# A change to a kernel

A Trainium2 kernel in raw Bass. Each change is traced through the code before it is run; then its result is given, and at the end why.

## The inputs

The reference program's inputs, by name, type and shape:

~~~text
x: float32 [4, 512, 512]
cond_2048: float32 [4, 512]
pos_BxS: int32 [4, 512]
mask_1x1xSxS_ff0: float32 [1, 1, 512, 512]
L0_cond_Wqkv: float32 [1536, 512]
L0_cond_q_bias: float32 [512]
L0_cond_v_bias: float32 [512]
L0_cond_scale_mul_log: float32 [1, 16, 1, 1]
L0_cond_Wproj: float32 [512, 512]
L0_cond_bproj: float32 [512]
L0_cond_Wada: float32 [3072, 512]
L0_cond_bada: float32 [3072]
L0_cond_Wfc1: float32 [2048, 512]
L0_cond_bfc1: float32 [2048]
L0_cond_Wfc2: float32 [512, 2048]
L0_cond_bfc2: float32 [512]
L1_cond_W_ada: float32 [1024, 512]
L1_cond_b_ada: float32 [1024]
L1_cond_Wq: float32 [512, 512]
L1_cond_Wkd: float32 [128, 512]
L1_cond_Wku: float32 [128, 128]
L1_cond_Wvu: float32 [128, 128]
L1_cond_Wo: float32 [512, 512]
L2_cond_ln1_w: float32 [512]
L2_cond_ln1_tw: float32 [512, 512]
L2_cond_ln2_w: float32 [512]
L2_cond_ln2_tw: float32 [512, 512]
L2_cond_Wq: float32 [512, 512]
L2_cond_Wk: float32 [64, 512]
L2_cond_Wv: float32 [64, 512]
L2_cond_Wo: float32 [512, 512]
L2_cond_Wg: float32 [2048, 512]
L2_cond_Wu: float32 [2048, 512]
L2_cond_Wd: float32 [512, 2048]
L3_cond_W1: float32 [8, 64, 256]
L3_cond_b1: float32 [8, 256]
L3_cond_W2: float32 [8, 256, 64]
L3_cond_b2: float32 [8, 64]
L3_cond_emb_W: float32 [512, 1024]
L3_cond_emb_b: float32 [1024]
L3_cond_ln_g: float32 [512]
L3_cond_ln_b: float32 [512]
L3_cond_out_W: float32 [512, 512]
L3_cond_out_b: float32 [512]
~~~

## The kernel

This version passes the check below. Parts that the changes do not touch are left out, as marked.

~~~python
from contextlib import ExitStack
import numpy as np
import concourse.bass as bass
from concourse import mybir
F32 = mybir.dt.float32
F32R = mybir.dt.float32r
I32 = mybir.dt.int32
ALU = mybir.AluOpType
ACT = mybir.ActivationFunctionType
AX = mybir.AxisListType
P = 128
B, T, C = 4, 512, 512
NT = T // P
# ... lines 14 to 21 left out
def f32(ap):
    return ap.bitcast(F32)
class Scope:
    def __init__(self, nc, ctx, tag):
        self.nc, self.ctx, self.tag, self.sems = nc, ctx, tag, []
    def sb(self, name, shape, dt=F32):
        return self.ctx.enter_context(self.nc.sbuf_tensor(f"{self.tag}_{name}", shape, dt))
    def ps(self, name, shape, dt=F32):
        return self.ctx.enter_context(self.nc.psum_tensor(f"{self.tag}_{name}", shape, dt))
    def sem(self, name):
        self.sems.append(self.ctx.enter_context(self.nc.semaphore(f"{self.tag}_{name}")))
        return self.sems[-1]
# ... lines 34 to 57 left out
def bcast_rows(ap, n=P):
    return bass.AP(ap.tensor, ap.offset, [[0, n]] + list(ap.ap))
# ... lines 60 to 66 left out
def modulation_bias(v, R, g, ps):
    raw = ps[:, 0:NK * B].rearrange("p (m b) -> p m b", b=B)
    bias = R.mb[:, g, :, None].to_broadcast([P, NK, B])
# ... lines 70 to 74 left out
def condition(nc, R, D):
    with ExitStack() as ctx:
        S = Scope(nc, ctx, "cond")
# ... lines 78 to 86 left out
        w_in = [S.sem(f"w_in{i}") for i in range(RING)]
        small_in, x_in, silu_done, mod_mm, gam_mm = (
            S.sem(n) for n in ("small_in", "x_in", "silu_done", "mod_mm", "gam_mm"))
        mod_read = S.sem("mod_read")
        id_zero, id_done, rows_done, rows_out, tabs = (
            S.sem(n) for n in ("id_zero", "id_done", "rows_done", "rows_out", "tabs"))
        with nc.Block() as block:
            @block.sync
            def _(sp):
# ... lines 96 to 107 left out
                sp.dma_start(D["gam_rows"].rearrange("g b c -> b g c"), grow[:]).then_inc(rows_out, 16)
# ... lines 109 to 111 left out
            def _(pool):
                pool.memset(R.ident[:], 0.0).then_inc(id_zero, 1)
# ... lines 114 to 139 left out
            def _(v):
# ... lines 141 to 148 left out
                for i in range(2):
                    v.wait_ge(gam_mm, i + 1)
                    v.tensor_tensor(grow[:, 2 * i], pg[i][0:B, :], arow[:, i], ALU.add).then_inc(rows_done, 1)
                    v.drain()
                    v.tensor_tensor(grow[:, 2 * i + 1], grow[:, 2 * i], brow[:, i], ALU.mult).then_inc(rows_done, 1)
# ... lines 154 to 159 left out
        self.tag, self.D, self.NG, self.nk, self.eps, self.rms = tag, D, NG, nk, eps, rms
# ... lines 161 to 163 left out
        self.width = (P, WIN, WIN, WIN) if self.local else tuple(P * c for c in chunks_by_tile)
# ... lines 165 to 168 left out
        self.U = NG * NT
        self.NO = 4 * D // P
# ... lines 171 to 178 left out
def attention(nc, R, D, L, scale_g, shift_g):
    U, NG, QW, KW, SW, NO = L.U, L.NG, L.QW, L.KW, L.SW, L.NO
    QKW = QW + KW
    QKV = QW + KW + L.VW
    HD = L.D
    NTILE = 4 * U
    LAG = 6
    AHEAD = 2 if L is L0 else 1
    NP = 8
# ... lines 188 to 192 left out
    GS = 4 * NT
    is0, is1, is2 = L is L0, L is L1, L is L2
# ... lines 195 to 198 left out
    with ExitStack() as ctx:
        S = Scope(nc, ctx, L.tag)
# ... lines 201 to 221 left out
        if not is0:
            kst = S.sb("kst", [P, NT, L.nks, SW], F32R)
        qT = S.sb("qT", [SW, 4, T], F32R)
        kT = S.sb("kT", [SW, 4 if is0 else 2 * L.nks, P + 3 * WIN if is1 else T], F32R)
        V = S.sb("V", [P, VS, NT, L.VW])
        prob = S.sb("prob", [P, NP, T])
        PT = S.sb("PT", [P, 4, T])
        oTh = S.sb("oTh", [P, NK, T], F32R)
        oTl = S.sb("oTl", [P, NK, T], F32R)
        st6 = S.sb("st6", [P, NT, 6])
        mv = S.sb("mv", [P, NT, 2])
        rs4 = S.sb("rs4", [P, 4, NT])
# ... lines 234 to 240 stand in the diff
        beat = S.sb("beat", [P, NP])
# ... lines 242 to 249 stand in the diff
            cosF = S.sb("cosF", [P, NTAB, HD])
            sinS = S.sb("sinS", [P, NTAB, HD])
            rot = S.sb("rot", [P, NT, QKW])
        if is1:
# ... lines 254 to 258 left out
            VF = S.sb("VF", [P, VS, 3, L.VW])
            wmod = S.sb("wmod", [P, 2, NK, C])
            shift = S.sb("shift", [P, NK, B])
            wmod_in = [S.sem(f"wmod_in{i}") for i in range(2)]
            mod_mm, mod_done = S.sem("mod_mm"), S.sem("mod_done")
            GROUPS = (L2_SCALE1, L2_SCALE2, L3_SCALE, L3_SHIFT)
        if is2:
# ... lines 266 to 268 left out
            half = HD // 2
            ang = prob[:, 0, :].rearrange("p (t h) -> p t h", h=half)
            trn = prob[:, 1, :].rearrange("p (t h) -> p t h", h=half)
            red = prob[:, 2, :].rearrange("p (t h) -> p t h", h=half)
            cosr = prob[:, 3, :].rearrange("p (t h) -> p t h", h=half)
        psS = [S.ps(f"psS{i}", [P, 512]) for i in range(NS)]
        psT = [S.ps(f"psT{i}", [P, 512]) for i in range(2)]
        psO = [S.ps(f"psO{i}", [P, 512]) for i in range(NO)]
        psA = [S.ps(f"psA{i}", [P, 512]) for i in range(2)]
        w_in = [S.sem("w_in0"), S.sem("w_in1")]
        w_hi, w_lo, small_in = (S.sem(n) for n in ("w_hi", "w_lo", "small_in"))
# ... lines 280 to 287 stand in the diff
        ck_mm, ckh_done, ckl_done, tab_dve, tab_act, v_mm, v_done = (
            S.sem(n) for n in ("ck_mm", "ckh_done", "ckl_done", "tab_dve", "tab_act", "v_mm", "v_done"))
        chunks = split_chunks(WCOLS)
        WQ = C if is1 else 640
        EARLY = -(-o_wo // WCH)
        STACK_AT = (9, 11, 13, 14) if is0 else (10, 12, 13, 14)
        usual = {2: 0, 4: 1, 6: 2, 9: 3}
        PROJ_AT = {(0, s): 2 * NT + t for s, t in usual.items()}
        PROJ_AT.update({(NG - 1, s): 2 * NT + t for s, t in usual.items()})
# ... lines 297 to 303 stand in the diff
            n = n % NTILE
            return NS - 2 if n == NTILE - 1 and NTILE % NS else n % NS
        def since(n):
            return next(d for d in range(1, NTILE) if s_bank(n - d) == s_bank(n))
        def w3(w, off, n, k):
            return w[:, off + k * n:off + (k + 1) * n]
# ... lines 310 to 315 stand in the diff
                    if g >= 0 and (more or hg + g < NG):
                        todo.append(("proj", hg + g, x))
                if is0 and (more or hg + 1 < NG) and s in V_AT:
                    todo.append(("v", hg + 1, V_AT.index(s)))
                if not is0 and more and hg == NG - 1:
                    if 0 <= s - PROJ0 < NT:
                        todo.append(("proj", NG, s - PROJ0))
                    if 0 <= s - PROJ0 - NT < 2:
                        todo.append(("kv", NG, s - PROJ0 - NT))
                    if is1 and s - PROJ0 - NT == 2:
                        todo.append(("far", NG, 0))
# ... lines 327 to 334 left out
            if hg < NG and (more or hg < NG - 1):
                if not is0 and s == GS - 5:
                    todo += [("k", hg + 1, i) for i in range(L.nks)]
                if s >= GS - 4:
                    todo.append(("q", hg + 1, s - (GS - 4)))
                    if is0:
                        todo.append(("k", hg + 1, s - (GS - 4)))
            return todo
        START = ([("norm", 0, t) for t in range(NT)] + [("proj", 0, t) for t in range(NT)]
                 + ([("ck", 0, 0)] if is1 else [])
                 + ([("v", 0, 0), ("v", 0, 1)] + [("proj", 1, t) for t in range(NT)] if is0 else
                    [("kv", 0, 0), ("kv", 0, 1)] + ([("far", 0, 0)] if is1 else []))
                 + ([] if is0 else [("k", 0, i) for i in range(L.nks)]))
# ... lines 348 to 354 stand in the diff
            return out
        def steps(first, more):
            before = [] if first else [((kind, hg - NG, x), i) for (kind, hg, x), i in banked(first, True, False)[-1]]
            for n, todo in enumerate(banked(first, more, not more)):
                m = n - LAG
                yield n, todo, before, None if (first and m < 0) or m > NTILE + CL else m
                before = todo
        with nc.Block() as block:
            @block.sync
            def _(sp):
                if is0:
                    sp.dma_start(mask[:], D["attn_bias"].rearrange("(t p) k -> p t k", p=P)).then_inc(small_in, 16)
                    sp.dma_start(qb[:], bcast_rows(D["q_bias"])).then_inc(small_in, 16)
# ... lines 368 to 371 left out
                else:
                    sp.dma_start(pos[:], D["pos"]).then_inc(small_in, 16)
                    sp.dma_start(invf[:], bcast_rows(D["inv_freq"])).then_inc(small_in, 16)
                    sp.wait_ge(tab_dve, 3)
                for i, (o, n) in enumerate(chunks):
                    if i >= 2:
                        sp.wait_ge(w_lo, i - 1)
                    sp.dma_start(stage[:, i % 2, 0:n], D[L.tag + "_w"][:, o:o + n]).then_inc(w_in[i % 2], 16)
                if is1:
                    for n, g in enumerate(GROUPS):
                        if n >= 2:
                            sp.wait_ge(mod_mm, n - 1)
                        sp.dma_start(wmod[:, n % 2], D["wmod"][g]).then_inc(wmod_in[n % 2], 16)
                if is0:
# ... lines 386 to 393 stand in the diff
                def norm_transposes(bn, t, ps):
                    pe.wait_ge(xn_done, NT * bn + (t + 1))
                    for k in range(NK):
                        mm = pe.transpose(ps[:, k * P:(k + 1) * P], xn[:, t % XS, k * P:(k + 1) * P], R.ident[:])
# ... lines 398 to 411 left out
                def project(b, hg, t, ps):
                    pe.wait_ge(hT_done, NT * (b + hg // NG) + (t + 1))
                    if is0:
                        c0 = hg % NG * 384
# ... lines 416 to 436 left out
                def project_v(hg, i, ps):
                    c0 = hg % NG * 384 + 256
# ... lines 439 to 445 left out
                def out_projection(bo, t, ps):
                    pe.wait_ge(ol_done, NG * NO * (bo + 1))
# ... lines 448 to 454 left out
                def run(job, i, b, bn, bo):
                    kind, hg, x = job
                    g = b * NG + hg
                    for w in freed[i]:
                        pe.wait_ge(*w)
                    if kind == "norm":
                        norm_transposes(bn, x, psA[i])
                        freed[i] = [(hf_done, NT * bn + (x + 1))]
                    elif kind == "mod":
# ... lines 464 to 469 stand in the diff
                    elif kind == "proj":
                        project(b, hg, x, psA[i])
                        freed[i] = [(raw_done, NRAW * (g if is0 else bn) + (x + 1))]
                    elif kind == "v":
                        project_v(hg, x, psA[i])
                        freed[i] = [(v_done, 2 * g + (x + 1))]
                    elif kind == "kv":
                        project_kv(bn, x, psA[i])
                        freed[i] = [(raw_done, NRAW * bn + (NT + x + 1))]
                    elif kind == "far":
# ... lines 480 to 495 left out
                def scores(b, n, first):
# ... lines 497 to 499 left out
                    if qt == 0:
# ... lines 501 to 503 left out
                        elif j == 0:
                            pe.wait_ge(kT_done, L.nks * (g + 1))
                    if n >= since(n) or not first:
                        pe.wait_ge(min_done, b * NTILE + (n - since(n) + 1))
# ... lines 508 to 511 left out
                    elif is1:
# ... lines 513 to 516 left out
                        mm = pe.matmul(out, q, kT[:, hg % 2 * 2 + 1, 0:w], start=False, stop=True)
                    mm.then_inc(s_done, 1)
                def pT_copied(b, m):
                    u, j = divmod(m, 4)
                    return (pT_act, 3 * U * b + (3 * u + j + 1)) if j < 3 else (pT_dve, U * b + (u + 1))
# ... lines 522 to 528 stand in the diff
                        mm = pe.transpose(psT[m % 2][:, c * P:(c + 1) * P], prob[:, m % NP, k0:k0 + P], R.ident[:])
                    mm.then_inc(pT_mm, 1)
                def weigh(b, u, first):
                    hg, qt = divmod(u % U, NT)
                    pe.wait_ge(*pT_copied(b, 4 * u + 2))
                    pe.wait_ge(*pT_copied(b, 4 * u + 3))
# ... lines 535 to 542 stand in the diff
                            o, row = divmod(j * HD, P)
                            v0 = j * HD if L.nk == 4 else 0
                            if is1 and c == 1:
                                v, rows = VF[0:FAR, hg % VS, qt - 1, :], FAR
                            else:
                                v, rows = V[:, hg % VS, qt if is1 else c, v0:v0 + HD], P
                            mm = pe.matmul(psO[o][row:row + HD, qt * P:(qt + 1) * P],
                                           v, PT[0:rows, j, c * P:(c + 1) * P],
                                           start=(c == 0), stop=(c == nk - 1))
                    mm.then_inc(pv_done, 1)
                def batch(b, first, more):
                    q_k = [(qT_done, 4 * NG * b + 4), (kT_done, L.nks * (NG * b + 1))]
                    freed[0], freed[1] = q_k, q_k
                    for n, todo, _, m in steps(first, more):
                        if m is not None and m % 4 == CL and not (first and m == CL):
                            weigh(b, m // 4 - 1, first)
                        if n + AHEAD < NTILE:
                            scores(b, n + AHEAD, first)
                        elif more and n < NTILE:
                            scores(b + 1, n + AHEAD - NTILE, False)
                        if m is not None and m < NTILE:
                            transposes(b, m, first)
                        for job, i in todo:
                            run(job, i, b, b + 1, b - 1 if n < NTILE else b)
# ... lines 567 to 579 left out
            def _(act):
                def norm_evacuate(bn, t, ps):
                    act.wait_ge(lnT_done, NT * bn + (t + 1))
                    for k in range(NK):
                        bias = R.zero[:] if is2 else mod[:, 1, k:k + 1]
                        op = act.activation(xn[:, t % XS, k * P:(k + 1) * P], ps[:, k * P:(k + 1) * P], ACT.Identity,
                                            bias=bias, scale=mod[:, 0, k:k + 1])
                    op.then_inc(hf_done, 1)
                def raw_copy(b, hg, t, ps, start):
# ... lines 589 to 596 left out
                    if is0:
                        act.activation(raw[:, t, hg % 2, :], ps[:, 0:QKW], ACT.Copy).then_inc(raw_done, 1)
# ... lines 599 to 601 left out
                def kv_copy(b, hg, i, ps, start):
# ... lines 603 to 615 left out
                    act.activation(rawv[:, tt, :], src[:, :, VALL:2 * VALL], ACT.Copy).then_inc(raw_done, 1)
# ... lines 617 to 630 left out
                def v_copy(b, hg):
                    bn = b + (1 if hg == NG else 0)
                    act.wait_ge(raw_done, NRAW * (bn + 1))
                    c0 = hg % NG * HD if is1 else 0
                    if is1:
                        act.activation(VF[0:FAR, hg % VS], farv[0:FAR, :, c0:c0 + HD], ACT.Copy)
                    act.activation(V[:, hg % VS], rawv[:, :, c0:c0 + HD], ACT.Copy).then_inc(v_done, 1)
                def run(job, i, b, bn, start=False):
                    kind, hg, x = job
# ... lines 640 to 645 stand in the diff
                        act.activation(ckh[:], psA[i][:], ACT.Copy).then_inc(ckh_done, 1)
                    elif kind == "proj":
                        raw_copy(b, hg, x, psA[i], start)
                    elif kind == "v":
                        act.wait_ge(v_mm, 2 * g + (x + 1))
                        act.activation(V[:, hg % VS, 2 * x:2 * x + 2, :],
                                       psA[i][:, 0:2 * P].rearrange("p (t c) -> p t c", t=2),
                                       ACT.Copy).then_inc(v_done, 1)
                    elif kind == "kv":
                        kv_copy(b, hg, x, psA[i], start)
                    elif kind == "far":
                        act.wait_ge(proj_done, NRAW * (b + (1 if hg == NG else 0)) + NRAW)
                        act.activation(farv[0:FAR], psA[i][0:FAR, 0:3 * P].rearrange("p (q c) -> p q c", c=P),
                                       ACT.Copy).then_inc(raw_done, 1)
                    elif kind == "k":
                        slot = x if is0 else hg % 2 * L.nks + x
                        act.wait_ge(kT_mm, L.nks * g + (x + 1))
                        if is1:
                            k_copy(slot, psA[i]).then_inc(kT_done, 1)
                        else:
                            act.activation(kT[:, slot, :], psA[i][0:SW, :], ACT.Copy).then_inc(kT_done, 1)
                    elif kind == "q":
                        act.wait_ge(qT_mm, 4 * g + (x + 1))
                        act.activation(qT[:, x, :], psA[i][0:SW, :], ACT.Copy).then_inc(qT_done, 1)
                def exps(b, n):
                    w = L.width[n // 4 % NT]
                    act.wait_ge(min_done, b * NTILE + (n + 1))
                    src = prob[:, n % NP, :]
                    act.activation(prob[:, n % NP, 0:w], src[:, 0:w], ACT.Exp, bias=nmin[:, n % NP:n % NP + 1],
                                   scale=-1.0,
                                   accum_out=ssum[:, n % NP:n % NP + 1]).then_inc(exp_done, 1)
                def pT_copy(b, m, first):
                    u, j = divmod(m, 4)
                    w = P * L.parts[u % NT]
                    act.wait_ge(pT_mm, b * NTILE + (m + 1))
                    if not (first and u == 0):
# ... lines 682 to 692 stand in the diff
                        if copy and (m - CL) % 4 > 0:
                            pT_copy(b, m - CL, first)
                        if n < NTILE:
# ... lines 696 to 702 stand in the diff
                        if not is0 and n % GS == VCP and (n // GS < NG - 1 or more and n // GS == NG - 1):
                            v_copy(b, n // GS + 1)
                if is2:
                    sin3 = sinS[:, :, half:]
                    act.wait_ge(tab_dve, 1)
# ... lines 708 to 710 left out
                def split_hi(some):
                    for i in some:
                        o, n = chunks[i]
                        act.wait_ge(w_in[i % 2], 16 * (i // 2 + 1))
                        act.activation(wh[:, o:o + n], stage[:, i % 2, 0:n], ACT.Copy).then_inc(w_hi, 1)
# ... lines 716 to 729 left out
            def _(v):
# ... lines 731 to 749 left out
                def norm_rows(b, t):
# ... lines 751 to 753 left out
                    else:
                        v.tensor_scalar(xn[:, t % XS, :], R.X[:, b * NT + t, :], mv[:, t, 0:1], rs4[:, 1, t:t + 1],
                                        ALU.subtract, ALU.mult).then_inc(xn_done, 1)
# ... lines 757 to 766 left out
                def head_view(ap, c0, n):
                    return ap[:, :, c0:c0 + n * HD].rearrange("p t (j d) -> p t j d", d=HD)
                def of_group(hg):
                    return raw[:, :, hg % NR, :]
                def qk_squares(b, hg):
                    w_hg = hg % NG
                    v.wait_ge(raw_done, NT * (b * NG + hg + 1))
                    x = of_group(hg)
                    v.tensor_tensor(x[:, :, 0:QW], x[:, :, 0:QW],
                                    qb[:, None, w_hg * P:(w_hg + 1) * P].to_broadcast([P, NT, P]), ALU.add)
# ... lines 777 to 783 stand in the diff
                                    sq.rearrange("p t (j d) -> p t j d", d=HD), AX.X, ALU.add)
                    v.drain()
                    v.tensor_scalar_max(nrm[:, 0, :], nrm[:, 0, :], 1e-24)
                    v.drain()
                    rsqrt_guess(v, *qk_tiles)
                def qk_factors(hg):
                    rsqrt_newton(v, *qk_tiles)
                    w_hg = hg % NG
                    r4 = nrm[:, 1, :].rearrange("p (t j) -> p t j", j=8)
# ... lines 793 to 840 left out
                def stack_k(b, hg, start=False):
                    g = b * NG + hg
                    if not start:
                        v.wait_ge(kT_mm, L.nks * g)
# ... lines 845 to 853 left out
                def run(job, i, b, bn, bo):
                    kind, hg, x = job
                    g = b * NG + hg
                    if kind == "mod":
                        v.wait_ge(mod_mm, x + 1)
                        modulation_bias(v, R, GROUPS[x], psA[i]).then_inc(mod_done, 1)
                        if GROUPS[x] == L3_SHIFT:
                            gain, bias = (R.gb[:, n, :, None].to_broadcast([P, NK, B]) for n in range(2))
# ... lines 862 to 866 left out
                    elif kind == "ck":
# ... lines 868 to 872 left out
                        v.tensor_tensor(ckl[:], psA[i][:], f32(ckh[:]), ALU.subtract).then_inc(ckl_done, 1)
                    elif kind == "out":
                        residual(bo, x, psA[i])
                def minima(b, n, first):
                    qt = n // 4 % NT
                    w = L.width[qt]
                    v.wait_ge(s_done, b * NTILE + (n + 1))
                    if not (first and n < NP):
                        v.wait_ge(pT_mm, b * NTILE + (n - NP + 1))
                    other = mask[:, qt, 0:w] if L.masked else R.zero[:, 0:1].to_broadcast([P, w])
                    v.memset(beat[:, n % NP:n % NP + 1], 0.0)
# ... lines 884 to 893 stand in the diff
                    v.wait_ge(pT_mm, b * NTILE + (m + 1))
# ... lines 895 to 913 stand in the diff
                    else:
                        v.tensor_tensor(x, ps[:], x, ALU.add).then_inc(out_done, 1)
                def prepare(b, s, hg):
                    if is0:
# ... lines 918 to 928 left out
                    else:
                        first_half, second_half, cos, add = (6, 7, 8, 9) if hg == NG else (1, 3, 5, 7)
# ... lines 931 to 942 left out
                def batch(b, first, more):
                    for n, _, todo, m in steps(first, more):
                        hg, s = divmod(n, GS)
                        if m is not None and (m - CL) % 4 == 3 and m - CL < NTILE and not (first and m < CL):
                            pT_copy(b, m - CL, first)
# ... lines 948 to 954 stand in the diff
                            if 1 <= s - NORM0 + 6 <= NT:
                                norm_stats(b + 1, s - NORM0 + 5)
                            if s == NORM0 - 2:
                                norm_guess(b + 1)
                                rsqrt_newton(v, *rs_tiles)
                            if s == NORM0 - 1:
                                rsqrt_newton(v, *rs_tiles)
                                rsqrt_newton(v, *rs_tiles)
                            if s - NORM0 - 2 in NORM_T:
# ... lines 964 to 970 stand in the diff
                    v.drain()
                v.wait_ge(small_in, 16 * NSMALL)
                if is2:
                    rope_angles(v, pos, posf, invf, ang, trn, red, cosr, tab_dve)
# ... lines 975 to 1008 left out
                else:
# ... lines 1010 to 1014 left out
                    for i in range(L.nks):
# ... lines 1016 to 1019 left out
                        run(("k", 0, j), banks[("k", 0, j)], 0, 0, 0)
                batch(0, True, True)
                with v.Fori(1, B - 1) as b:
                    batch(b, False, True)
# ... lines 1024 to 1050 stand in the diff
    c1 = 6.28125
    c2 = float(np.float32(np.round((two_pi - c1) * 2 ** 21) / 2 ** 21))
    c3 = float(np.float32(two_pi - c1 - c2))
    rnd = 12582912.0
    pi = 3.1415925
# ... lines 1056 to 1058 left out
    v.tensor_tensor(ang, posf[:, :, None].to_broadcast([P, n, h]), invf[:, None, :].to_broadcast([P, n, h]), ALU.mult)
# ... lines 1060 to 1073 left out
def mlp(nc, R, D, tag, swiglu, eps, scale_g, shift_g):
    NM = 3 if swiglu else 2
    MW = NK * BLK
    MT = BLK // P
    NBLK = HID // BLK
    BODY = 2 * B
    with ExitStack() as ctx:
        S = Scope(nc, ctx, tag)
# ... lines 1082 to 1094 left out
        if not swiglu:
            b1c = S.sb("b1c", [P, 2 * MT])
            G = S.sb("G", [P, B, C])
            share = S.sb("share", [P, NT, C])
            bG = share
# ... lines 1100 to 1102 left out
            wmod_in, mod_mm = S.sem("wmod_in"), S.sem("mod_mm")
# ... lines 1104 to 1106 left out
        w_in = [S.sem(f"w_in{i}") for i in range(2)]
        w_hi, w_lo, small_in, xn_done, lnT_done, hf_done, hT_done, xg_done = (
            S.sem(n) for n in ("w_hi", "w_lo", "small_in", "xn_done", "lnT_done", "hf_done", "hT_done", "xg_done"))
        up_mm, act_done, hid_done, hh_done, hl_done, y_mm, y_read, x_done = (
            S.sem(n) for n in ("up_mm", "act_done", "hid_done", "hh_done", "hl_done", "y_mm", "y_read", "x_done"))
        def mat(w, par, i, k, n):
            return w[:, par, i, k * n:(k + 1) * n]
        with nc.Block() as block:
            @block.sync
            def _(sp):
                def load(blk, par):
                    sp.dma_start(stage[:, par], D[tag + "_w"][blk]).then_inc(w_in[par], 16)
                if not swiglu:
                    sp.dma_start(b1[:], D["b1"]).then_inc(small_in, 16)
                    for b in range(B):
                        sp.dma_start(G[:, b, :], bcast_rows(D["gam_rows"][2, b])).then_inc(small_in, 16)
                        sp.dma_start(bG[:, b, :], bcast_rows(D["gam_rows"][3, b])).then_inc(small_in, 16)
# ... lines 1124 to 1135 left out
            def _(pe):
# ... lines 1137 to 1144 left out
                def down(s0, s):
                    par, g = divmod(s, B)
                    pe.wait_ge(hl_done, s0 * MT + MT * (s + 1))
                    for t in range(NT):
                        if s > 0:
                            pe.wait_ge(y_read, s0 * NT + (NT * (s - 1) + t + 1))
# ... lines 1151 to 1156 left out
                def body(i, first=False):
                    s0 = i * BODY
# ... lines 1159 to 1173 left out
                def up(s0, s):
                    par, g = divmod(s, B)
                    for m in range(MT):
                        if s > 0:
                            pe.wait_ge(hid_done if swiglu else act_done, s0 * MT + (MT * (s - 1) + m + 1))
# ... lines 1179 to 1198 left out
            def _(act):
                def split_hi(par, m, count):
                    act.wait_ge(w_in[par], count)
                    act.activation(wh[:, par, m, :], stage[:, par, m, :], ACT.Copy).then_inc(w_hi, 1)
                for m in range(NM):
                    split_hi(0, m, 16)
                def norm_evacuate(b):
                    for k in range(NK):
# ... lines 1207 to 1209 left out
                        bias = R.zero[:] if swiglu else R.M[:, shift_g, k, b:b + 1]
# ... lines 1211 to 1216 left out
                def body(i, more, first=False):
# ... lines 1218 to 1221 left out
                    for s in range(BODY):
                        par, g = divmod(s, B)
                        for m in range(MT):
# ... lines 1225 to 1232 left out
                            else:
                                if n >= MT:
                                    act.wait_ge(hl_done, i * (BODY * MT) + (n - MT + 1))
                                act.activation(hid[:, m, :], psG[m][:], ACT.Gelu_apprx_tanh,
                                               bias=b1c[:, par * MT + m:par * MT + m + 1]
# ... lines 1238 to 1254 left out
            def _(v):
# ... lines 1256 to 1274 left out
                def norm_row(b, t):
# ... lines 1276 to 1281 left out
                    else:
                        v.tensor_scalar(xn[:, t, :], x, mv[:, n, 0:1], rs4[:, 1, n:n + 1],
                                        ALU.subtract, ALU.mult).then_inc(xn_done, 1)
# ... lines 1285 to 1299 left out
                def residual(i, s, first=False):
                    g = s % B
                    for t in range(NT):
                        v.wait_ge(y_mm, i * (BODY * NT) + (NT * s + t + 1))
                        if swiglu:
                            x = R.X[:, g * NT + t, :]
                            v.tensor_tensor(x, psY[t][:], x, ALU.add).then_inc(y_read, 1)
                        else:
                            if first and s == 0 and t == 0:
                                v.wait_ge(xg_done, 1)
                            if s > 0:
                                v.wait_ge(x_done, i * (BODY * NT) + (NT * (s - 1) + t + 1))
                            v.tensor_tensor(share[:, t, :], psY[t][:], G[:, g, :], ALU.mult).then_inc(y_read, 1)
                def body(i, more, first=False):
                    for s in range(BODY):
                        par, g = divmod(s, B)
                        for m in range(MT):
                            n = MT * s + m
                            v.wait_ge(act_done, i * (BODY * MT) + (n + 1))
                            if swiglu:
                                if n >= MT:
                                    v.wait_ge(hl_done, i * (BODY * MT) + (n - MT + 1))
                                v.tensor_tensor(hid[:, m, :], gate[:, m, :], psU[m][:],
                                                ALU.mult).then_inc(hid_done, 1)
# ... lines 1324 to 1344 left out
            def _(pool):
# ... lines 1346 to 1350 left out
                if not swiglu:
                    pool.wait_ge(small_in, 16 * (1 + 2 * B))
                    for n in range(B * NT):
# ... lines 1354 to 1358 left out
                        add = pool.tensor_tensor(x, x, bG[:, n // NT, :], ALU.add)
                    add.then_inc(xg_done, 1)
                    pool.drain()
                def add_share(i, s):
                    for t in range(NT):
                        pool.wait_ge(y_read, i * (BODY * NT) + (NT * s + t + 1))
                        x = R.X[:, (s % B) * NT + t, :]
                        pool.tensor_tensor(x, x, share[:, t, :], ALU.add).then_inc(x_done, 1)
# ... lines 1367 to 1379 left out
def experts(nc, R, D):
    E, LAT, FFN = 8, 64, 256
    MT = FFN // P
# ... lines 1383 to 1386 left out
    with ExitStack() as ctx:
        S = Scope(nc, ctx, "l3")
# ... lines 1389 to 1411 left out
        w_in = [S.sem(f"w_in{i}") for i in range(2)]
        w_hi, w_lo, small_in, xs_done, xT_mm, xT_done = (
            S.sem(n) for n in ("w_hi", "w_lo", "small_in", "xs_done", "xT_mm", "xT_done"))
        h_mm, h_done, hh_done, hl_pool, hl_dve, y_mm, yf_done, yf_mm, yn_done = (
            S.sem(n) for n in ("h_mm", "h_done", "hh_done", "hl_pool", "hl_dve", "y_mm", "yf_done", "yf_mm",
                               "yn_done"))
        yT_mm, z_done, zT_done, out_mm, xo_done, out_done, stored = (
            S.sem(n) for n in ("yT_mm", "z_done", "zT_done", "out_mm", "xo_done", "out_done", "stored"))
        chunks = split_chunks(WCOLS)
        with nc.Block() as block:
            @block.sync
            def _(sp):
                sp.dma_start(b1[:], D["l3_b1"]).then_inc(small_in, 16)
                sp.dma_start(b2[:], D["l3_b2"]).then_inc(small_in, 16)
                sp.dma_start(ob[:], bcast_rows(D["l3_ob"])).then_inc(small_in, 16)
# ... lines 1427 to 1430 left out
                for b in range(B):
                    sp.wait_ge(out_done, NT * (b + 1))
                    sp.dma_start(D["out"][b].rearrange("(t p) c -> p t c", p=P),
                                 R.X[:, NT * b:NT * b + NT, :]).then_inc(stored, 16)
                sp.wait_ge(stored, 16 * B)
            @block.tensor
            def _(pe):
# ... lines 1438 to 1453 left out
                def up(b, e):
                    pe.wait_ge(xT_done, b * E + (e + 1))
                    for m in range(MT):
# ... lines 1457 to 1459 left out
                        c0 = e * FFN + m * P
# ... lines 1461 to 1499 left out
                def batch(b, first):
                    turn[0] = 0
                    x_transposes(b)
                    up(b, 0)
                    for e in range(E):
                        if e + 1 < E:
                            up(b, e + 1)
                        down(b, e, first)
                        if e + 1 == HALF and not first:
                            finish(b - 1)
                        if e >= HALF and not first:
                            out_projection(b - 1, [e - HALF])
                    y_transposes(b)
                    ring.clear()
                    if not first:
                        pe.wait_ge(out_done, NT * b)
# ... lines 1516 to 1523 left out
            def _(act):
                turn = [0]
                for i, (o, n) in enumerate(chunks):
                    act.wait_ge(w_in[i % 2], 16 * (i // 2 + 1))
                    act.activation(wh[:, o:o + n], stage[:, i % 2, 0:n], ACT.Copy).then_inc(w_hi, 1)
                def hidden(b, e):
                    for m in range(MT):
# ... lines 1531 to 1534 left out
                        act.activation(hid[:, m, :], psH[m][:], ACT.Gelu, bias=b1[:, n:n + 1]).then_inc(h_done, 1)
                def finish(b):
                    for k in range(NK):
# ... lines 1538 to 1540 left out
                        act.activation(z[:, k % 2, :], psX[turn[0] % 2][:], ACT.Silu,
                                       bias=mod[:, 1, k:k + 1], scale=mod[:, 0, k:k + 1]).then_inc(z_done, 1)
                        turn[0] += 1
                def batch(b, first):
                    turn[0] = 0
                    for e in range(E):
                        act.wait_ge(xT_mm, b * E + (e + 1))
                        act.activation(xT[:, e, :], psX[turn[0] % 2][:], ACT.Copy).then_inc(xT_done, 1)
                        turn[0] += 1
                    hidden(b, 0)
                    for e in range(E):
                        if e + 1 < E:
                            hidden(b, e + 1)
                        if e + 1 == HALF and not first:
                            finish(b - 1)
                            turn[0] += NT
                        if e % 2 == 1:
                            k = e // 2
                            act.wait_ge(y_mm, b * E + (e + 1))
                            act.activation(yf[:, k, :], psY[k][:], ACT.Identity,
                                           bias=b2[:, k:k + 1]).then_inc(yf_done, 1)
# ... lines 1562 to 1568 left out
            def _(v):
# ... lines 1570 to 1592 left out
                def norm_y(b):
# ... lines 1594 to 1605 left out
                    for t in range(NT):
                        v.tensor_scalar(y[:, t, :], psY[t][:], mv[:, t, 0:1], rs4[:, 1, t:t + 1],
                                        ALU.subtract, ALU.mult).then_inc(yn_done, 1)
# ... lines 1609 to 1616 left out
                def residual(b, tiles):
                    v.wait_ge(xo_done, b + 1)
                    for t in tiles:
                        v.wait_ge(out_mm, NT * b + (t + 1))
                        x = R.X[:, bass.ds(b * NT + t, 1), :].rearrange("p o c -> p (o c)")
                        v.tensor_tensor(x, psX[turn[0] % 2][:], x, ALU.add).then_inc(out_done, 1)
                        turn[0] += 1
                def batch(b, first, last=False):
                    turn[0] = E
                    hidden_hi(b, 0, first)
                    for e in range(E):
                        if e + 1 < E:
                            hidden_hi(b, e + 1, first)
                        if e + 1 == HALF and not first:
                            finish(b - 1)
                        if e >= HALF and not first:
                            residual(b - 1, [e - HALF])
                        if e in (1, 2) and not last:
                            x_parts(b + 1, (0, 1) if e == 1 else (2, 3))
                    norm_y(b)
# ... lines 1637 to 1650 left out
            def _(pool):
                pool.wait_ge(small_in, 48)
                with pool.Fori(0, B) as b:
                    for e in range(E):
# ... lines 1655 to 1657 left out
                        if e == 1:
                            for t in range(NT):
                                x = R.X[:, bass.ds(b * NT + t, 1), :].rearrange("p o c -> p (o c)")
                                add = pool.tensor_tensor(x, x, ob[:], ALU.add)
                            add.then_inc(xo_done, 1)
def build(nc, D):
    with ExitStack() as ctx:
        R = Scope(nc, ctx, "res")
        R.X = R.sb("X", [P, B * NT, C])
        R.ident = R.sb("ident", [P, P])
        R.identr = R.sb("identr", [P, P], F32R)
        R.M = R.sb("M", [P, NMOD, NK, B])
        R.cT = R.sb("cT", [P, NK, B])
        R.sc = R.sb("sc", [P, NK, B])
        R.mb = R.sb("mb", [P, NMOD, NK])
        R.gb = R.sb("gb", [P, 2, NK])
        R.smB = R.sb("smB", [P, 16])
        R.vb = R.sb("vb", [P, NK])
        R.zero = R.sb("zero", [P, 1])
# ... lines 1677 to 1752 left out
def kernel(**inputs):
# ... lines 1754 to 1757 left out
    D = {k[3:]: nc.dram_tensor(k, v.shape, mybir.dt.from_np(v.dtype), kind="ExternalInput").ap()
         for k, v in arrays.items()}
    D["gam_rows"] = nc.dram_tensor("gam_rows", (4, B, C), F32, kind="Internal").ap()
    D["out"] = nc.dram_tensor("out", (B, T, C), F32, kind="ExternalOutput").ap()
# ... lines 1762 to 1764 left out
~~~

## The check

Each version is built for the chip and then run in the instruction-level simulator with its race detector on. The run must end, and the outputs must be finite and agree with the reference within bounds. A version can fail by a data race, a semaphore race, a deadlock, NaN or inf, wrong values, a read of memory that it has not written, or a refusal by the build. The simulator fills memory that was never written with NaN and refuses most reads of bytes that still belong to an earlier tile.

## Change 1, to the kernel above

~~~diff
--- before.py
+++ after.py
@@ -234,7 +234,8 @@
         mod = S.sb("mod", [P, 2, NK])
         nmin = S.sb("nmin", [P, NP])
         ssum = S.sb("ssum", [P, NP])
-        rinv = S.sb("rinv", [P, NP])
+        rinv = S.sb("rinv", [P, 2, NO, P])
+        rT = S.sb("rT", [P, NO, T])
         stage = prob[:, 0:8].rearrange("p s t -> p (s t)").rearrange("p (r w) -> p r w", w=WCH)
         if L.masked:
             mask = S.sb("mask", [P, NT, L.width[-1]])
@@ -242,8 +243,7 @@
         if is0:
             qb = S.sb("qb", [P, C])
             G = S.sb("G", [P, C])
-            bG = S.sb("bG", [P, C])
-            nrm = S.sb("nrm", [P, 4, 4 * 8])
+            nrm = S.sb("nrm", [P, 3, 4 * 8])
             sq = xn[:].rearrange("p r c -> p (r c)").rearrange("p (t w) -> p t w", w=QKW)
         if L.rope:
             NTAB = NT if is1 else B * NT
@@ -280,8 +280,9 @@
         xn_done, lnT_done, hf_done, hT_done = (S.sem(n) for n in ("xn_done", "lnT_done", "hf_done", "hT_done"))
         proj_done, raw_done, st_done, kst_done = (S.sem(n) for n in ("proj_done", "raw_done", "st_done", "kst_done"))
         qT_mm, kT_mm, qT_done, kT_done = (S.sem(n) for n in ("qT_mm", "kT_mm", "qT_done", "kT_done"))
-        s_done, min_done, exp_done, rinv_done, p_done = (
-            S.sem(n) for n in ("s_done", "min_done", "exp_done", "rinv_done", "p_done"))
+        s_done, min_done, exp_done, rinv_done = (
+            S.sem(n) for n in ("s_done", "min_done", "exp_done", "rinv_done"))
+        rT_mm, rT_done, on_done = (S.sem(n) for n in ("rT_mm", "rT_done", "on_done"))
         pT_mm, pT_act, pT_dve, pv_done, oh_done, ol_done = (
             S.sem(n) for n in ("pT_mm", "pT_act", "pT_dve", "pv_done", "oh_done", "ol_done"))
         out_mm, out_done, g_in, xg_done = (S.sem(n) for n in ("out_mm", "out_done", "g_in", "xg_done"))
@@ -297,7 +298,8 @@
         PROJ_AT.update({(NG - 2, 10): 2 * NT, (NG - 2, 11): 2 * NT + 1, (NG - 1, 0): NT + 2, (NG - 1, 1): NT + 3})
         V_AT = (7, 8)
         MOD_AT = (21, 22, 36, 37)
-        OUT_AT = (9, 10, 11, 20) if is0 else (12, 13, 14, 15)
+        OUT_AT = (10, 11, 19, 21) if is0 else (12, 13, 14, 15)
+        RT_AT = {9: (0, 0), 2: (-1, 1)}
         NRAW = NT if is0 else NT + 3 if is1 else NT + 2
         NSMALL = 3 if is1 else 2
         def s_bank(n):
@@ -310,6 +312,8 @@
         def jobs(n, first, more):
             hg, s = divmod(n, GS)
             todo = []
+            if s in RT_AT and n <= NTILE + 2 and not (first and n == 2):
+                todo.append(("rT", hg + RT_AT[s][0], RT_AT[s][1]))
             if hg < NG:
                 if is0:
                     g, x = divmod(PROJ_AT.get((hg if hg >= NG - 2 else 0, s), -1), NT)
@@ -348,7 +352,7 @@
         for j in range(4):
             START += [("q", 0, j), ("k", 0, j)] if is0 else [("q", 0, j)]
         def banked(first, more, last):
-            n_, out = 0, []
+            n_, out = int(first), []
             for n in range(NTILE + (OUT_AT[-1] + 2 if last else 0)):
                 out.append([(job, (n_ + i) % 2) for i, job in enumerate(jobs(n, first, more))])
                 n_ += len(out[-1])
@@ -386,8 +390,9 @@
                     for b in range(B):
                         if b > 0:
                             sp.wait_ge(out_done, NT * b)
+                        sp.dma_start(G[:], bcast_rows(D["gam_rows"][1, b])).then_inc(g_in, 16)
+                        sp.wait_ge(xg_done, b + 1)
                         sp.dma_start(G[:], bcast_rows(D["gam_rows"][0, b])).then_inc(g_in, 16)
-                        sp.dma_start(bG[:], bcast_rows(D["gam_rows"][1, b])).then_inc(g_in, 16)
             @block.tensor
             def _(pe):
                 freed = {0: [], 1: []}
@@ -464,6 +469,14 @@
                         pe.wait_ge(wmod_in[x % 2], 16 * (x // 2 + 1))
                         modulation_products(pe, R, GROUPS[x], wmod[:, x % 2], psA[i]).then_inc(mod_mm, 1)
                         freed[i] = [(mod_done, x + 1)]
+                    elif kind == "rT":
+                        pe.wait_ge(rinv_done, 2 * g + x + 1)
+                        for o in range(NO):
+                            for t in range(2):
+                                c0 = (2 * o + t) * P
+                                mm = pe.transpose(psA[i][:, c0:c0 + P], rinv[:, t, o, :], R.ident[:])
+                        mm.then_inc(rT_mm, 1)
+                        freed[i] = [(rT_done, 2 * g + (x + 1))]
                     elif kind == "ck":
                         latent(bn, psA[i])
                         freed[i] = [(ckl_done, bn + 1)]
@@ -522,7 +535,7 @@
                 def transposes(b, m, first):
                     if not (first and m < 2):
                         pe.wait_ge(*pT_copied(b, m - 2))
-                    pe.wait_ge(p_done, b * NTILE + (m + 1))
+                    pe.wait_ge(exp_done, b * NTILE + (m + 1))
                     qt = m // 4 % NT
                     for c in range(L.parts[qt]):
                         k0 = (FAR if qt and c == 0 else 0) if is1 else c * P
@@ -535,8 +548,7 @@
                     if qt == 0:
                         pe.wait_ge(v_done, (b * NG + (u // NT + 1)) * (2 if is0 else 1))
                     if qt == 0 and not (first and u == 0):
-                        pe.wait_ge(oh_done, b * NG * NO + u // NT * NO)
-                        pe.wait_ge(ol_done, b * NG * NO + u // NT * NO)
+                        pe.wait_ge(on_done, b * NG * NO + u // NT * NO)
                     nk = L.parts[qt]
                     for c in range(nk):
                         for j in range(4):
@@ -640,6 +652,13 @@
                     g = b * NG + hg
                     if kind == "norm":
                         norm_evacuate(bn, x, psA[i])
+                    elif kind == "rT":
+                        act.wait_ge(rT_mm, 2 * g + (x + 1))
+                        if x == 0:
+                            act.wait_ge(ol_done, NO * g)
+                        act.activation(rT[:, :, x * 2 * P:(x + 1) * 2 * P],
+                                       psA[i][:, 0:NO * 2 * P].rearrange("p (o q) -> p o q", o=NO),
+                                       ACT.Copy).then_inc(rT_done, 1)
                     elif kind == "ck":
                         act.wait_ge(ck_mm, bn + 1)
                         far_copy(farh, psA[i])
@@ -682,11 +701,11 @@
                         act.wait_ge(pv_done, b * U + u)
                     act.activation(PT[:, j, 0:w], psT[m % 2][:, 0:w], ACT.Copy).then_inc(pT_act, 1)
                 def o_copy(b, hg):
-                    act.wait_ge(pv_done, b * U + (hg + 1) * NT)
                     for o in range(NO):
                         k = hg % NG * NO + o
+                        act.wait_ge(on_done, b * NG * NO + (hg * NO + o + 1))
                         bias = R.vb[:, k:k + 1] if is0 else R.zero[:]
-                        act.activation(oTh[:, k, :], psO[o][:], ACT.Identity, bias=bias).then_inc(oh_done, 1)
+                        act.activation(oTh[:, k, :], rT[:, o, :], ACT.Identity, bias=bias).then_inc(oh_done, 1)
                 def batch(b, first, more):
                     for n, _, todo, m in steps(first, more):
                         copy = m is not None and (m - CL) % 4 < 3 and m - CL < NTILE and not (first and m < CL)
@@ -696,7 +715,7 @@
                             exps(b, n)
                         if copy and (m - CL) % 4 == 0:
                             pT_copy(b, m - CL, first)
-                        if n % GS == LAG + 1 and n <= NTILE + LAG + 1 and not (first and n == LAG + 1):
+                        if n % GS == LAG + 2 and n <= NTILE + LAG + 2 and not (first and n == LAG + 2):
                             o_copy(b, n // GS - 1)
                         for job, i in todo:
                             run(job, i, b, b + 1)
@@ -777,7 +796,7 @@
                     v.drain()
                     v.tensor_tensor(sq, x, x, ALU.mult)
                 if is0:
-                    qk_tiles = (nrm[:, 1, :], nrm[:, 0, :], nrm[:, 2, :], nrm[:, 3, :].bitcast(I32))
+                    qk_tiles = (nrm[:, 1, :], nrm[:, 0, :], nrm[:, 2, :], nrm[:, 2, :].bitcast(I32))
                 def qk_norms():
                     v.drain()
                     v.tensor_reduce(nrm[:, 0, :].rearrange("p (t j) -> p t j", j=8),
@@ -884,10 +903,16 @@
                     v.tensor_tensor_reduce(prob[:, n % NP, 0:w], psS[s_bank(n)][:, 0:w], other,
                                            -L.scale, BIG, ALU.add, ALU.min,
                                            nmin[:, n % NP:n % NP + 1]).then_inc(min_done, 1)
-                def inverse_sums(b, u):
+                def inverse_sums(b, u, first):
                     v.wait_ge(exp_done, b * NTILE + (4 * u + 4))
                     s0 = 4 * u % NP
-                    v.reciprocal(rinv[:, s0:s0 + 4], ssum[:, s0:s0 + 4]).then_inc(rinv_done, 1)
+                    if u % 2 == 0 and not (first and u < 2):
+                        v.wait_ge(rT_mm, b * 2 * NG + u // 2)
+                    sums = ssum[:, s0:s0 + 4].rearrange("p (o j) -> p o j", o=NO)[:, :, :, None]
+                    inv = v.reciprocal(rinv[:, u % 2].rearrange("p o (j d) -> p o j d", d=HD),
+                                       sums.to_broadcast([P, NO, 4 // NO, HD]))
+                    if u % 2 == 1:
+                        inv.then_inc(rinv_done, 1)
                 def pT_copy(b, m, first):
                     u, j = divmod(m, 4)
                     w = P * L.parts[u % NT]
@@ -895,19 +920,24 @@
                     if not (first and u == 0):
                         v.wait_ge(pv_done, b * U + u)
                     v.tensor_copy(PT[:, j, 0:w], psT[m % 2][:, 0:w]).then_inc(pT_dve, 1)
+                def o_scale(b, hg):
+                    v.wait_ge(pv_done, b * U + (hg + 1) * NT)
+                    v.wait_ge(rT_done, 2 * (b * NG + hg + 1))
+                    for o in range(NO):
+                        v.tensor_tensor(rT[:, o, :], psO[o][:], rT[:, o, :], ALU.mult).then_inc(on_done, 1)
                 def o_rest(b, hg):
                     for o in range(NO):
                         k = hg % NG * NO + o
                         v.wait_ge(oh_done, b * NG * NO + (hg * NO + o + 1))
                         bias = R.vb[:, k:k + 1] if is0 else R.zero[:]
-                        v.scalar_tensor_tensor(oTl[:, k, :], psO[o][:], bias, f32(oTh[:, k, :]), ALU.add,
+                        v.scalar_tensor_tensor(oTl[:, k, :], rT[:, o, :], bias, f32(oTh[:, k, :]), ALU.add,
                                                ALU.subtract).then_inc(ol_done, 1)
                 def residual(bo, t, ps):
                     v.wait_ge(out_mm, NT * bo + (t + 1))
                     x = R.X[:, bo * NT + t, :]
                     if is0:
                         if t == 0:
-                            v.wait_ge(xg_done, bo + 1)
+                            v.wait_ge(g_in, 32 * (bo + 1))
                         v.tensor_tensor(xn[:, t % XS, :], ps[:], G[:], ALU.mult)
                         v.drain()
                         v.tensor_tensor(x, x, xn[:, t % XS, :], ALU.add).then_inc(out_done, 1)
@@ -948,7 +978,7 @@
                         if n < NTILE:
                             minima(b, n, first)
                         if n % 4 == 0 and n <= NTILE and not (first and n == 0):
-                            inverse_sums(b, n // 4 - 1)
+                            inverse_sums(b, n // 4 - 1, first)
                         if hg < NG and (more or hg < NG - 1):
                             prepare(b, s, hg + 1)
                         if more and hg == NG - 2:
@@ -964,7 +994,9 @@
                                 norm_split(b + 1, NORM_T.index(s - NORM0 - 2))
                             if s - NORM0 + 1 in NORM_T:
                                 norm_rows(b + 1, NORM_T.index(s - NORM0 + 1))
-                        if s == LAG + 2 and n <= NTILE + LAG + 2 and not (first and n == LAG + 2):
+                        if s == LAG + 1 and n <= NTILE + LAG + 1 and not (first and n == LAG + 1):
+                            o_scale(b, hg - 1)
+                        if s == LAG + 3 and n <= NTILE + LAG + 3 and not (first and n == LAG + 3):
                             o_rest(b, hg - 1)
                         for job, i in todo:
                             run(job, i, b, b + 1, b - 1 if n <= NTILE else b)
@@ -1024,27 +1056,14 @@
                 batch(B - 1, False, False)
             @block.gpsimd
             def _(pool):
-                def batch(b):
-                    for u in range(U):
-                        pool.wait_ge(rinv_done, b * U + (u + 1))
-                        w = L.width[u % NT]
-                        for j in range(4):
-                            s = (4 * u + j) % NP
-                            x, r = prob[:, s, 0:w], rinv[:, s:s + 1]
-                            if j == 0:
-                                op = pool.tensor_tensor(x, x, r.to_broadcast([P, w]), ALU.mult)
-                            else:
-                                op = pool.tensor_scalar(x, x, r, 1.0, ALU.mult, ALU.mult)
-                            op.then_inc(p_done, 1)
-                        if is0 and u >= U - 4:
-                            if u == U - 4:
-                                pool.wait_ge(g_in, 32 * (b + 1))
-                            x = R.X[:, b * NT + (u - (U - 4)), :]
-                            add = pool.tensor_tensor(x, x, bG[:], ALU.add)
-                            if u == U - 1:
-                                add.then_inc(xg_done, 1)
-                with pool.Fori(0, B) as b:
-                    batch(b)
+                if is0:
+                    with pool.Fori(0, B) as b:
+                        pool.wait_ge(rinv_done, 2 * (b * NG + NG - 1))
+                        pool.wait_ge(g_in, 32 * b + 16)
+                        for t in range(NT):
+                            x = R.X[:, bass.ds(b * NT + t, 1), :].rearrange("p o c -> p (o c)")
+                            add = pool.tensor_tensor(x, x, G[:], ALU.add)
+                        add.then_inc(xg_done, 1)
         S.close()
 def rope_angles(v, pos, posf, invf, ang, trn, red, cosr, done):
     two_pi = 2.0 * np.pi
~~~

### Trace

1. The hunks, in order.
 - `rinv` becomes `[P, 2, NO, P]` and `rT` `[P, NO, T]` is new. `bG` goes, and `nrm` drops from 4 to 3 rows.
 - `p_done` goes. `rT_mm`, `rT_done` and `on_done` arrive.
 - `OUT_AT` for is0 becomes (10, 11, 19, 21). `RT_AT` and the "rT" jobs are added, and `banked` starts at `int(first)`.
 - sync: `G` is loaded twice per batch.
 - PE: the rT transposes go into `psA`; `transposes` waits on `exp_done`; `weigh` waits on `on_done`.
 - ACT: the rT copy is added; `o_copy` reads `rT`, at s=8.
 - DVE: `qk_tiles` shares row 2; `inverse_sums` broadcasts; `o_scale` runs at s=7 and `o_rest` at s=9; `residual` waits on `g_in`.
 - Pool: only the is0 bias add remains.

2. Is the algebra the same? P is left unnormalised and each output row is multiplied later by 1/sum. Head j lands at `o, row = divmod(j * HD, P)`. `rinv[:, u % 2]` viewed as `p o (j d)` has P/HD = 4/NO heads per o, because NO = 4·HD/P, so the view and the broadcast `[P, NO, 4 // NO, HD]` agree. The transpose of `rinv[:, t, o, :]` puts channels on partitions and queries on columns, at c0=(2o+t)·128. With NO=2 the last column is 512, one bank exactly. The copy to `rT[:, :, x*256:(x+1)*256]` gives qt=2x+t, the same columns `psO` uses. `vb` is still added after normalising. The values match.

3. Is `rinv` written before it is read, and not overwritten early? `inverse_sums` runs at n=4u+4 and increments on odd u.
 - Job rT(0,0) at n=9 waits for `rinv_done` 1, given by u=1 at n=8. rT(0,1) at n=18 waits for 2, given by u=3 at n=16.
 - Reuse: u=2 at n=12 waits for `rT_mm` ≥ 1, and u=4 at n=20 for ≥ 2.
 - Batch 1: n=0 handles u=-1 (slot 1, s0=4, odd, increments). n=2 gives job hg=-1, g=NG-1, and waits for 2(NG-1)+2=2NG. u=0 at n=4 waits for `rT_mm` ≥ 2NG, which that job supplies.
 - Last batch: n=NTILE+2 is admitted, and s=9 at NTILE+9 is excluded.
 Both halves of a slot pair are released by one count that follows all their transposes, so both slots are guarded.

4. Does the shared `rT` survive? ACT writes x=0 after `ol_done` ≥ NO·g, so `o_rest` of group g-1 has read it; x=1 follows on the same queue. `o_scale` waits for `rT_done` ≥ 2(g+1) and for `pv_done`, multiplies in place with a single PSUM operand, and increments `on_done`. `o_copy` waits for `on_done` per o. `o_rest` waits for `oh_done`, which follows `on_done`, so its read of DVE's own earlier write passes through a semaphore. The Trainium skill's VectorE page warns that program order alone does not make such a read safe; the round trip answers it.

5. Can these waits cycle? Consumers run jobs one step late. For group 1, ACT runs rT(1,0) at n=26, needing `o_rest` at DVE n=25. That needs `o_copy` at ACT n=24, and that needs `o_scale` at DVE n=23. `o_scale` needs rT(0,1), copied at ACT n=19, and the fourth `weigh`. CL is not printed. `m % 4 == CL`, and the earlier `o_copy` at n=23 waiting for the same count, point to n=22 or 23. `weigh` comes first in its PE step and needs PT copies already issued. The next weigh into `psO` (u=4) comes four steps later and waits for `on_done` NO. All edges run forward. At the tail, n=NTILE+9 is within both ranges.

6. Do the `psA` banks agree across engines? `before` in batch 1 is computed with first=False, while batch 0 ran with first=True. Batch 0 lacks the one rT job at n=2; the four out jobs are an even count. `int(first)` restores the parity, so the last step has the same banks. An rT job sets `freed[i]` to `rT_done` 2g+x+1, exactly the count of its ACT copy. DVE's `run` shows no branch for "rT" among its printed lines.

7. What did removing the Pool stage order? `transposes` now waits for `exp_done` m+1, one increment per tile, directly after the in-place exp. `minima` still waits for `pT_mm` before overwriting a slot of `prob` and `nmin`. `ssum`: exps(n) waits for `min_done` n+1, and that minima stands on DVE after the reciprocal of tile n-8 (issued by n-4). VectorE's queue is strict FIFO by the Trainium skill's PSUM page, and the minima itself carries the increment, so the reciprocal precedes it.

8. `G` now holds two rows in turn. For b=0: the load brings `g_in` to 16; Pool waits for 16, adds, and sets `xg_done` to 1; sync then loads row 0, bringing 32; `residual` waits for 32. For b=1: sync first waits for `out_done` 4, then 48, Pool, 64. No two `g_in` DMAs are in flight together, so 16 cannot be met by a mixture. Pool's X[b] add waits for `rinv_done` 2(b·NG+NG-1), in batch b, after DVE's norms of X[b]. `residual` follows through xg → DMA → `g_in`. The Pool operands are all SBUF.

9. `OUT_AT` moves. `out_projection` at n=10 needs `ol_done` from n=9 of the same batch, which is available. Output tile 3 at n=21 still reads `oTh`; the group-0 overwrite at n=24 comes after `on_done`, hence after weigh at n≥22 on PE's ordered queue. `residual` scribbles on `xn[:, t % XS]`, which `sq` aliases; DVE now does so at s=11, 12, 4 and 6. The is0 steps of `prepare` are left out, so whether `sq` is live there cannot be read. Printed lines show no clash.

10. `nrm` with three rows: float and int scratch share row 2. `rsqrt_guess` is left out; a shift into the int view followed by Newton use of the float view would be sequential. No printed line uses row 3.

11. Space: L0 grows by 3072−32−2048−128=864 bytes; with NO=2 growth is 6112 bytes per partition. The total cannot be formed. PSUM is unchanged.

12. Weighing. The riskiest new access is ACT's rewrite of `rT` while DVE and ACT may still be reading the previous group; `act.wait_ge(ol_done, NO * g)` closes it. Residual doubt lies in the `sq` schedule, the shared `nrm` row and SBUF space, none shown to fail. A pass is forecast.

Verdict before the run: it passes the check (chance of passing: 79 in 100).

### Result

The version passed the check. It also gave the right result on a Trainium2 chip.

## Why change 1 passed

A near version failed with a data race:

~~~text
PsumBankConflict: PSUM bank conflict (core 0): Activation READ(l0a_psA0) and the earlier PE WRITE(l0a_psA0) both use PSUM bank 6, partitions 0-31, and nothing orders them: the earlier instruction is PE instruction #1328 and engine Activation is only synchronized with PE instructions through #1324.
Prior Instruction I-1921 :  PE Matmult out=[dt.float32r@l0a_psA0_set+384:[[512, 96], [1, 128]]] in=[dt.float32r@res_identr_set:[[128, 128], [1, 128]], dt.float32r@l0a_stack_set+1440:[[1536, 128], [1, 96]]] start_tensor_calc=True stop_tensor_calc=True is_transpose=True tile_size=(128, 128) tile_position=(0, 0)  update:S[l0a_kT_mm]++1
[cut]
~~~

From that version to this one:

~~~diff
--- before.py
+++ after.py
@@ -353,5 +353,5 @@
             START += [("q", 0, j), ("k", 0, j)] if is0 else [("q", 0, j)]
         def banked(first, more, last):
-            n_, out = 0, []
+            n_, out = int(first), []
             for n in range(NTILE + (OUT_AT[-1] + 2 if last else 0)):
                 out.append([(job, (n_ + i) % 2) for i, job in enumerate(jobs(n, first, more))])
~~~

The easiest place to break is the `psA` bank hand-off between batches. PE runs the current step's `todo`; ACT and DVE run `before`, one step late. For batch 1, `before` is rebuilt as `banked(first, True, False)[-1]` with first=False, while PE issued those jobs in batch 0 with first=True. The new guard `not (first and n == 2)` leaves out one rT job in batch 0, so with `n_, out = 0, []` the banks of batch 0's last step are flipped against the rebuilt list, as long as the other jobs that depend on `first`, such as the four out jobs, differ by an even count. `n_, out = int(first), []` makes up for the missing job.

The near version differs only in that line. Its message has ACT reading `l0a_psA0` while the PE transpose that increments `l0a_kT_mm` wrote it. Likely the reader is the last `q` copy: it waits on `qT_mm`, which fits sync through #1324, and reads the bank where the four transposes of the following `k` job, ending at #1328, were put.

The deciding rule is from the code: both engines must derive the same bank for a job, because the consumer's wait follows the job's kind, not the bank. The message confirms the break.

The trace in hindsight. The forecast was right. Step 6 decided it: it found the missing job at n=2, the rebuilt `before` and the parity that `int(first)` restores. Step 6's even count of out jobs rests on left-out lines. Step 5's weigh at n=22 or 23 is inferred, since CL is not printed. Steps 9 and 10 left `sq` and the shared `nrm` row open, behind left-out `prepare` and `rsqrt_guess`; step 11 left the space total open. The pass in the simulator and on the chip shows that none of these three breaks this version.

To carry over. When a job is added that the first batch skips, and two engines number the jobs separately to choose alternating PSUM banks, count the jobs before the batch boundary under each flag and check that both sides get the same bank there.
